# A change to a kernel

A Trainium2 kernel in Tile for eight cores. Each change is traced through the code before it is run; then its result is given, and at the end why.

## The inputs

From the reference program:

~~~python
kernel_name = 'mk_adaln_d1_jaxref_r4_0504c2'
~~~

The reference program's inputs, by name, type and shape, before any split over the cores:

~~~text
L0_attn_x: bfloat16 [2, 2048, 256]
L0_attn_w_attn: bfloat16 [256, 2056]
L0_attn_w_proj: bfloat16 [1024, 256]
L0_attn_ln_w: bfloat16 [64]
L0_ffn_Wr: bfloat16 [8, 256]
L0_ffn_W1: bfloat16 [8, 256, 1024]
L0_ffn_b1: bfloat16 [8, 1024]
L0_ffn_W2: bfloat16 [8, 1024, 256]
L0_ffn_b2: bfloat16 [8, 256]
L0_ffn_fw1: bfloat16 [256, 1024]
L0_ffn_fb1: bfloat16 [1024]
L0_ffn_fw2: bfloat16 [1024, 256]
L0_ffn_fb2: bfloat16 [256]
L0_c: bfloat16 [2, 256]
L0_wmod: bfloat16 [256, 1536]
~~~

## The kernel

This version passes the check below. Parts that the changes do not touch are left out, as marked.

~~~python
import math
import numpy as np
import concourse.bass as bass
from concourse import mybir
from concourse.act_sets import SETS
from concourse.kernels.custom_comms.operand import DstId, remote_transfer
from concourse.libnrt import PhysicalAddress, get_dma_mask_from_physical, logical_to_physical_core_id
F32 = mybir.dt.float32
BF16 = mybir.dt.bfloat16
U32 = mybir.dt.uint32
ALU = mybir.AluOpType
ACTF = mybir.ActivationFunctionType
AX = mybir.AxisListType
T = 2048
D = 256
NC4 = 4
E = 8
I = 1024
SLOT = 64
BIG = 1000.0
def input_shard_spec():
    return {"L0_attn_x": ("core_a", None, None), "L0_c": ("core_a", None)}
def _bf16(a):
    import ml_dtypes
    return np.asarray(a, dtype=np.float32).astype(ml_dtypes.bfloat16)
def _rope_tables():
    d = 64
    div = (2.0 * np.pi / float(T) ** (np.arange(0, d, 2, dtype=np.float32) / d)).astype(np.float32)
    ang = np.arange(T, dtype=np.float32)[:, None] * div[None, :]
    sin = np.repeat(np.sin(ang), 2, axis=-1).astype(np.float32)
    cos = np.repeat(np.cos(ang), 2, axis=-1).astype(np.float32)
    sgn = np.where(np.arange(d) % 2 == 0, -1.0, 1.0)
    cosT = np.concatenate([cos.T, cos.T], 0)
    sinT = np.concatenate([(sin * sgn).T, (sin * sgn).T], 0)
    return cosT, sinT
def _mean_free_basis():
    n = 64
    u = np.zeros((n, n))
    for k in range(1, n):
        u[k] = math.sqrt(2.0 / n) * np.cos(math.pi * (np.arange(n) + 0.5) * k / n)
    return u
NARMS = 512
LN_EXP_SET = next(i for i, s in enumerate(SETS) if s.name == "natural_log_exp_and_others")
# ... lines 44 to 56 left out
def kernel(tc, ins, outs):
# ... lines 58 to 62 left out
    c_in, wmod = ins["L0_c"], ins["L0_wmod"]
# ... lines 64 to 67 left out
    cos_d = nc.inline_tensor(_bf16(cosT), name="cosT")
    sin_d = nc.inline_tensor(_bf16(sinT), name="sinT")
    U = _mean_free_basis()
# ... lines 71 to 73 left out
    ub_d = nc.inline_tensor(_bf16(ublk), name="ublk")
# ... lines 75 to 83 left out
    cf = np.concatenate([np.eye(128), tri, np.ones((128, 128)), np.tile(np.arange(64.0), (128, 1)), np.tile(BIG + np.arange(64.0), (128, 1))], 1).astype(np.float32)
    smalls = np.concatenate([sqs, np.full((128, 1), 1e-5), np.full((128, 1), math.e), np.full((128, 1), -0.5)], 1).astype(np.float32)
    sm_d = nc.inline_tensor(smalls, name="smalls")
    cf_d = nc.inline_tensor(cf, name="cf32")
    NCF = cf.shape[1]
    from contextlib import ExitStack
    with ExitStack() as st:
        const = st.enter_context(tc.tile_pool(name="const", bufs=1))
        wk = st.enter_context(tc.tile_pool(name="wk", bufs=2))
        sm = st.enter_context(tc.tile_pool(name="sm", bufs=4))
        pS = st.enter_context(tc.tile_pool(name="pS", bufs=4, space=bass.MemoryType.PSUM))
        pacc = st.enter_context(tc.tile_pool(name="pacc", bufs=2, space=bass.MemoryType.PSUM))
        pm_ = st.enter_context(tc.tile_pool(name="pm", bufs=2, space=bass.MemoryType.PSUM))
        att = ExitStack()
        apool = att.enter_context(tc.tile_pool(name="apool", bufs=5))
        ap1 = att.enter_context(tc.tile_pool(name="ap1", bufs=1))
        def sbank():
            return pS.tile([128, 512], F32, name="sb", tag="sb")
        def yacc(cols=512):
            return pacc.tile([128, cols], F32, name="yacc", tag="yacc")
        def acc(cols=512, dt=F32):
            return pm_.tile([128, cols], dt, name="acc", tag="acc")
        nc.scalar.add_instruction(mybir.InstLoadActFuncSet(act_func_set_id=LN_EXP_SET, name=nc.get_next_instruction_name(), ins=[], outs=[]))
        cfs = const.tile([128, NCF], F32, name="cfs")
        smc = const.tile([128, 4], F32, name="smc")
        cbs = const.tile([128, 256], BF16, name="cbs")
        identb = const.tile([128, 128], BF16, name="identb_s")
        ubs = const.tile([128, 128], BF16, name="ubs")
        cT = const.tile([128, 2], BF16, name="cT")
        wmod_s = ap1.tile([128, 2, 1536], BF16, name="wmod_s")
        xs = ap1.tile([128, 16, D], BF16, name="xs")
        wqk = ap1.tile([128, 2, 6, 64], BF16, name="wqk")
        wsw = ap1.tile([128, 2, 6, 64], BF16, name="wsw")
        wv0 = ap1.tile([128, 2, 128], BF16, name="wv0")
        wv = ap1.tile([128, 2, 130], BF16, name="wv")
        coss = ap1.tile([128, T], BF16, name="coss")
        sins = ap1.tile([128, T], BF16, name="sins")
        wp0 = ap1.tile([128, 4, 2, D], BF16, name="wp0")
        wpp = const.tile([128, 8, D], BF16, name="wpp")
        lnw = const.tile([128, 1], F32, name="lnw")
        lnwb = const.tile([128, 1], BF16, name="lnwb")
        xown = const.tile([128, 4, D], BF16, name="xown")
        wr0 = const.tile([8, D], BF16, name="wr0")
        b2s = const.tile([8, D], BF16, name="b2s")
        b1b = const.tile([64, 128], BF16, name="b1b")
        b1s = const.tile([128, E, 8], F32, name="b1s")
        w1s = const.tile([128, E, 2, I], BF16, name="w1s")
        w2s = const.tile([128, E, 8, D], BF16, name="w2s")
        xr = x[0].rearrange("(n p) d -> p n d", p=128)
        wmr = wmod.rearrange("(k p) n -> p k n", p=128)
        war = w_attn.rearrange("(k p) n -> p k n", p=128)
        nc.sync.dma_start(out=xs[:, 0:4, :], in_=xr[:, 0:4, :])
        nc.scalar.dma_start(out=cT[:], in_=c_in[0].rearrange("(k p) -> p k", p=128))
        nc.scalar.dma_start(out=wmod_s[:, :, 0:512], in_=wmr[:, :, 0:512])
        nc.scalar.dma_start(out=ubs[:], in_=ub_d[:, :])
        nc.sync.dma_start(out=smc[:], in_=sm_d[:, :])
        nc.sync.dma_start(out=identb[:], in_=ident_d[:, :])
        nc.sync.dma_start(out=wqk[:, :, 4:6, :].rearrange("p k h d -> p k (h d)"), in_=war[:, :, bass.ds(j * 128 + 1024, 128)])
        for kt in range(2):
            for a in range(2):
                nc.sync.dma_start(out=wqk[:, kt, 2 * a:2 * a + 2, :],
                                  in_=war[:, kt, bass.ds(j * 256, 256)].rearrange("p (v a d) -> p a v d", v=2, a=2)[:, a])
        nc.sync.dma_start(out=wv0[:], in_=war[:, :, bass.ds(j * 128 + 1536, 128)])
        nc.sync.dma_start(out=wv[:, :, 128:130], in_=war[:, :, bass.ds(j * 2 + 2048, 2)])
        nc.sync.dma_start(out=coss[:, 0:1024], in_=cos_d[:, 0:1024])
        nc.sync.dma_start(out=sins[:, 0:1024], in_=sin_d[:, 0:1024])
        nc.sync.dma_start(out=xs[:, 4:8, :], in_=xr[:, 4:8, :])
        nc.sync.dma_start(out=cfs[:], in_=cf_d[:, :])
        nc.sync.dma_start(out=cbs[:], in_=cb_d[:, :])
        nc.sync.dma_start(out=wmod_s[:, :, 512:1536], in_=wmr[:, :, 512:1536])
        nc.sync.dma_start(out=xs[:, 8:12, :], in_=xr[:, 8:12, :])
        nc.sync.dma_start(out=coss[:, 1024:2048], in_=cos_d[:, 1024:2048])
        nc.sync.dma_start(out=sins[:, 1024:2048], in_=sin_d[:, 1024:2048])
        nc.sync.dma_start(out=xs[:, 12:16, :], in_=xr[:, 12:16, :])
        for s in range(2):
            nc.sync.dma_start(out=lnwb[64 * s:64 * s + 64, :], in_=ln_w.rearrange("(p o) -> p o", o=1))
        for s in range(4):
            src = w_proj[s * 256:s * 256 + 256, :].rearrange("(v q d) n -> v d q n", v=2, q=2)
            for v in range(2):
                nc.sync.dma_start(out=wp0[64 * v:64 * v + 64, s, :, :], in_=src[v])
        xown_r = x[0].rearrange("(c q) d -> q c d", q=512)
        nc.sync.dma_start(out=xown[:], in_=xown_r[bass.ds(j * 128, 128), :, :])
        nc.sync.dma_start(out=wr0[:], in_=Wr[:, :])
        nc.sync.dma_start(out=b2s[:], in_=b2[:, :])
        nc.sync.dma_start(out=b1b[:], in_=b1.rearrange("e (m p) -> (e m) p", p=128))
        for e in range(E):
            nc.sync.dma_start(out=w1s[:, e, :, :], in_=W1[e].rearrange("(k p) n -> p k n", p=128))
            nc.sync.dma_start(out=w2s[:, e, :, :], in_=W2[e].rearrange("(m p) n -> p m n", p=128))
        ident_f = cfs[:, 0:128]
        tri_f = cfs[:, 128:256]
        ones_f = cfs[:, 256:384]
# ... lines 175 to 182 left out
        sg = const.tile([128, 2], F32, name="sg")
        sil = const.tile([128, 2], BF16, name="sil")
        silb = ap1.tile([128, 2, 128], BF16, name="silb")
# ... lines 186 to 190 left out
        modc = const.tile([128, 8], F32, name="modc")
        gates = const.tile([128, 2, D], F32, name="gates")
        def mod_half(hf):
            pm = acc(4)
            for i in range(4):
                m = 6 * hf + i
                for kt in range(2):
                    nc.tensor.matmul(pm[:, i:i + 1], lhsT=wmod_s[:, kt, m * 128:(m + 1) * 128], rhs=sil[:, kt:kt + 1],
                                     start=(kt == 0), stop=(kt == 1))
            nc.vector.tensor_copy(modc[:, 4 * hf:4 * hf + 2], pm[:, 0:2])
            nc.vector.tensor_scalar_add(modc[:, 4 * hf + 2:4 * hf + 4], pm[:, 2:4], 1.0)
        def gate_rows():
            for i, m in enumerate((2, 5)):
                pg = acc(D)
                for kt in range(2):
                    nc.tensor.matmul(pg[:], lhsT=silb[:, kt, :], rhs=wmod_s[:, kt, m * D:(m + 1) * D],
                                     start=(kt == 0), stop=(kt == 1))
                yield
                sgn = wk.tile([128, D], F32, name="sgn")
                gv = gates[:, i, :]
                nc.vector.tensor_copy(gv, pg[:])
                nc.vector.tensor_scalar(sgn[:], gv, 0.0, 2.0, ALU.is_ge, ALU.mult)
                nc.vector.scalar_tensor_tensor(gv, gv, -1.0, gv, ALU.mult, ALU.max)
                nc.vector.tensor_scalar_max(gv, gv, 0.25)
                nc.vector.scalar_tensor_tensor(gv, sgn[:], -1.0, gv, ALU.add, ALU.mult)
                load["D"] += 1500
                yield
        wvT = ap1.tile([128, 256], BF16, name="wvT")
        def qkv_weights():
            nc.gpsimd.tensor_copy(wsw[:, :, :, 0::2], wqk[:, :, :, 1::2])
            nc.gpsimd.tensor_copy(wsw[:, :, :, 1::2], wqk[:, :, :, 0::2])
            pt = acc(256, BF16)
            for kt in range(2):
                nc.tensor.transpose(pt[:, kt * 128:kt * 128 + 128], wv0[:, kt, :], identb[:])
            nc.vector.tensor_copy(wvT[:], pt[:])
            pv = acc(256)
            for kt in range(2):
                nc.tensor.matmul(pv[:, kt * 128:kt * 128 + 128], lhsT=wvT[:, kt * 128:kt * 128 + 128], rhs=ubs[:], start=True, stop=True)
            nc.vector.tensor_copy(wv[:, :, 0:128], pv[:].rearrange("p (k n) -> p k n", k=2))
        hT = ap1.tile([128, 2, T], BF16, name="hT")
        qT = ap1.tile([128, 3, T], BF16, name="qT")
        vs = ap1.tile([128, 16, 2, 64], BF16, name="vs")
        run = const.tile([128, 2], F32, name="run")
        nc.vector.memset(run[:], 0.0)
        load = {"A": 0.0, "D": 0.0, "P": 0.0}
        def ln_qkv(c):
            yield
            mv = sm.tile([128, 4, 2], F32, name="mv")
            bs = sm.tile([128, 4, 6], F32, name="bs")
# ... lines 240 to 246 left out
            rs = sm.tile([128, 4], F32, name="rs")
            nc.scalar.activation(rs[:], mv[:, :, 1], ACTF.Ln, bias=eps5)
            nc.scalar.activation(rs[:], rs[:], ACTF.Exp, scale=-0.5)
            load["A"] += 300
            yield
            yield
            xn = wk.tile([128, 4, D], BF16, name="xn")
# ... lines 254 to 256 left out
            yield
            pt = acc(1024, BF16)
            for kt in range(2):
                for i in range(4):
                    nc.tensor.transpose(pt[:, kt * 512 + i * 128:kt * 512 + i * 128 + 128], xn[:, i, kt * 128:kt * 128 + 128], identb[:])
            yield
            for kt in range(2):
                nc.scalar.activation(hT[:, kt, c * 512:c * 512 + 512], pt[:, kt * 512:kt * 512 + 512], ACTF.Identity,
                                     bias=modc[:, kt:kt + 1], scale=modc[:, 2 + kt:3 + kt])
                load["A"] += 664
            yield
            cs = slice(c * 512, c * 512 + 512)
            pz = acc(8)
            pzr = pz[:].rearrange("p (i n) -> p i n", i=4)
            for i in range(4):
                for kt in range(2):
                    lh = hT[:, kt, c * 512 + i * 128:c * 512 + i * 128 + 128]
                    nc.tensor.matmul(pzr[:, i, :], lhsT=lh, rhs=wv[:, kt, 128:130], start=(kt == 0), stop=(kt == 1))
            yield
            z = sm.tile([128, 4, 2], F32, name="z")
            az = sm.tile([128, 4, 2], F32, name="az")
            lg = sm.tile([128, 8, 2], F32, name="lg")
            nc.vector.tensor_scalar_add(z[:], pzr[:, :, :], 6.906768)
            nc.vector.scalar_tensor_tensor(az[:], z[:], -1.0, z[:], ALU.mult, ALU.max)
            yield
            late = []
            for m in (2, 0, 1):
                pq = [acc(), acc()]
                for w_i, w in ((1, wsw), (0, wqk)):
                    for kt in range(2):
                        nc.tensor.matmul(pq[w_i][:], lhsT=w[:, kt, 2 * m:2 * m + 2, :].rearrange("p h d -> p (h d)"),
                                         rhs=hT[:, kt, cs], start=(kt == 0), stop=(kt == 1))
                yield
                if m == 2:
                    nc.scalar.activation(az[:], az[:], ACTF.Exp, scale=-1.0)
                    nc.scalar.activation(az[:], az[:], ACTF.Ln, bias=1.0)
                    load["A"] += 200
                t2 = wk.tile([128, 512], BF16, name="t2")
                m1 = wk.tile([128, 512], BF16, name="m1")
                nc.scalar.copy(t2[:], pq[1][:])
                nc.vector.tensor_mul(m1[:], pq[0][:], coss[:, cs])
                nc.gpsimd.tensor_mul(t2[:], t2[:], sins[:, cs])
                load["A"] += 478
                load["D"] += 602 + 335
                load["P"] += 1107
                for m_, m1_, t2_ in late:
                    nc.vector.tensor_add(qT[:, m_, cs], m1_[:], t2_[:])
                late = [(m, m1, t2)]
                if m == 0:
                    nc.vector.scalar_tensor_tensor(lg[:, 0:4, :], z[:], 0.0, az[:], ALU.min, ALU.subtract)
                    nc.vector.tensor_copy(lg[:, 4, :], run[:])
                    for i in range(3):
                        nc.vector.tensor_add(lg[:, 5 + i, :], lg[:, 4 + i, :], lg[:, i, :])
                    nc.vector.tensor_add(run[:], lg[:, 7, :], lg[:, 3, :])
                    load["D"] += 450
                yield
            pv, pG = acc(), acc(8)
            pvr = pv[:].rearrange("p (i n) -> p i n", i=4)
            nc.tensor.matmul(pG[:], lhsT=tri_f, rhs=lg[:, 0:4, :].rearrange("p a b -> p (a b)"), start=True, stop=False)
            nc.tensor.matmul(pG[:], lhsT=ones_f, rhs=lg[:, 4:8, :].rearrange("p a b -> p (a b)"), start=False, stop=True)
            for i in range(4):
                for kt in range(2):
                    lh = hT[:, kt, c * 512 + i * 128:c * 512 + i * 128 + 128]
                    nc.tensor.matmul(pvr[:, i, :], lhsT=lh, rhs=wv[:, kt, 0:128], start=(kt == 0), stop=(kt == 1))
            yield
            wdec = sm.tile([128, 4, 2], F32, name="wdec")
            nc.scalar.activation(wdec[:].rearrange("p a b -> p (a b)"), pG[:], ACTF.Exp, scale=-1.0)
            load["A"] += 100
            for m_, m1_, t2_ in late:
                nc.vector.tensor_add(qT[:, m_, cs], m1_[:], t2_[:])
            for i in range(4):
                nc.vector.tensor_mul(vs[:, 4 * c + i, :, :], pvr[:, i, :].rearrange("p (v d) -> p v d", v=2),
                                     wdec[:, i, :].unsqueeze(2).broadcast_to([128, 2, 64]))
            nc.vector.tensor_copy(vs[:, 4 * c:4 * c + 4, :, 0], wdec[:])
            load["D"] += 900
            yield
        yrecv = [const.tile([128, 4, 2, 128], BF16, name=f"yrecv{c}") for c in range(4)]
        sq_n = [0]
        ysends = {}
        def s_mm(c, p, si):
            off = max(0, si - 4 * c) * 128
            pss = [sbank(), sbank()]
            for h in range(2):
                hp = slice(64 * h, 64 * h + 64)
                nc.tensor.matmul(pss[h][:, off:], lhsT=qT[hp, 2, si * 128:si * 128 + 128],
                                 rhs=qT[hp, p, c * 512 + off:c * 512 + 512], start=True, stop=True)
            return c, p, si, off, pss, apool.tile([128, 2, 512], BF16, name="at", bufs=8)
        def squares(unit):
            c, p, si, off, pss, at = unit
            f = (512 - off) / 512
            for h in range(2):
# ... lines 348 to 353 left out
                else:
                    s0 = apool.tile([128, 512], BF16, name="s0", bufs=4)
# ... lines 356 to 367 left out
        acs, sent, step_no = {}, {}, [0]
        def av(unit):
            c, p, si, off, _, at = unit
            first, last = si == 4 * c, si == (4 * c - 1 if c else 3)
            if first:
                acs[c, p] = yacc()
            for h in range(2):
                nc.tensor.matmul(acs[c, p][64 * h:64 * h + 64, off:], lhsT=vs[:, si, h, :], rhs=at[:, h, off:],
                                 start=first, stop=last, skip_group_check=True)
            return last
        def norm(cc, c, p):
            yield
            if p == 0:
                ysends[c] = apool.tile([128, 4, 2, 128], BF16, name="ysend", bufs=2)
            ysend, ac = ysends[c], acs[c, p]
            sq = wk.tile([128, 512], BF16, name="sq")
            nc.scalar.activation(sq[:], ac[:], ACTF.Square, scale=sqscale)
            load["A"] += 571
            yield
            pV = acc()
            nc.tensor.matmul(pV[:], lhsT=ohead_b, rhs=sq[:], start=True, stop=True)
            yield
            r = wk.tile([128, 512], F32, name="r")
            nc.scalar.activation(r[:], pV[:], ACTF.Ln)
            nc.scalar.activation(r[:], r[:], ACTF.Exp, scale=-0.5)
            load["A"] += 998
            yield
            yield
            nc.vector.tensor_mul(ysend[:, 0:4, p, :], ac[:].rearrange("p (s t) -> p s t", s=4), r[:].rearrange("p (s t) -> p s t", s=4))
            load["D"] += 602
            yield
            if p == 1:
                yield
                exchange(cc, c)
                sent[c] = step_no[0]
                yield
        def exchange(cc, c):
            ysend, recv = ysends[c], cc.sems[c]
            for arm in tc.SwitchCoreId([mybir.EngineType.Pool], n=NARMS):
                cc.remote_dma_fused([
                    remote_transfer(
                        dst_ids=[DstId(rid=pa.rid, pnc=pa.pnc)], dma_engine_mask=mask, remote_sem=recv.sem,
                        src=ysend[:, t % 4, :, :], dst=yrecv[c][:, arm.logical % 4, :, :])
                    for t, pa, mask in group_writes(arm)
                ])
            cc.wait_inc(recv, 16, acquire=[yrecv[c][:]])
        def proj_weights():
            yield
            nc.vector.tensor_copy(lnw[:], lnwb[:])
            ul = ap1.tile([128, 128], BF16, name="ul")
            nc.vector.tensor_scalar_mul(ul[:], ubs[:], lnw[:])
            yield
            for sp in range(0, 8, 2):
                pws = [acc(D), acc(D)]
                for i in range(2):
                    nc.tensor.matmul(pws[i][:], lhsT=ul[:], rhs=wp0[:, sp // 2, i, :], start=True, stop=True)
                yield
                for i in range(2):
                    nc.vector.tensor_mul(wpp[:, sp + i, :], pws[i][:], gates[:, 0, :])
                load["D"] += 670
                yield
        wrT = const.tile([128, 2, 8], F32, name="wrT")
        b2g = const.tile([8, D], BF16, name="b2g")
        def router_weights():
            pr, pb = acc(16, BF16), acc(64, BF16)
            for kt in range(2):
                nc.tensor.transpose(pr[:, kt * 8:kt * 8 + 8], wr0[:, kt * 128:kt * 128 + 128], identb[0:8, 0:8])
            nc.tensor.transpose(pb[:], b1b[:], identb[0:64, 0:64])
            yield
            nc.vector.tensor_copy(wrT[:].rearrange("p a b -> p (a b)"), pr[:])
            nc.vector.tensor_mul(b2g[:], b2s[:], gates[0:8, 1, :])
            nc.vector.tensor_copy(b1s[:].rearrange("p a b -> p (a b)"), pb[:])
            yield
        x1 = const.tile([128, 4, D], F32, name="x1")
        xg = const.tile([128, 2, E, 4, SLOT], BF16, name="xg")
        selw = const.tile([128, 4, E, SLOT], BF16, name="selw")
        wtT = const.tile([8, 4, 128], BF16, name="wtT")
        def token_tile(c):
            pp = acc(D)
            for sp in range(8):
                nc.tensor.matmul(pp[:], lhsT=yrecv[c][:, sp // 2, sp % 2, :], rhs=wpp[:, sp, :], start=(sp == 0), stop=(sp == 7))
            yield
            nc.vector.tensor_add(x1[:, c, :], pp[:], xown[:, c, :])
            bs = sm.tile([128, 6], F32, name="bs2")
            mv = sm.tile([128, 2], F32, name="mv2")
            nc.vector.bn_stats(bs[:], x1[:, c, :])
            nc.vector.bn_aggr(mv[:], bs[:])
            rs = sm.tile([128, 1], F32, name="rs2")
# ... lines 456 to 469 left out
            xnf = wk.tile([128, D], F32, name="xnf")
            xnb = wk.tile([128, D], BF16, name="xnb")
# ... lines 472 to 479 left out
            h2T = wk.tile([128, 2, 128], F32, name="h2T")
# ... lines 481 to 488 left out
            lgt = sm.tile([128, 8], F32, name="lgt")
            nc.vector.tensor_copy(lgt[:], pl[:])
            top = sm.tile([128, 8], F32, name="top")
            idx = sm.tile([128, 8], U32, name="idx")
            nc.vector.max(top[:], lgt[:])
            nc.vector.max_index(idx[:], top[:], lgt[:])
            w12 = sm.tile([128, 2], F32, name="w12")
            ex = sm.tile([128, 1], F32, name="ex")
# ... lines 497 to 501 left out
            oh = sm.tile([128, 2, 8], F32, name="oh")
            nc.vector.tensor_tensor(oh[:], iota64[:, 0:8].unsqueeze(1).broadcast_to([128, 2, 8]),
                                    idx[:, 0:2].unsqueeze(2).broadcast_to([128, 2, 8]), ALU.is_equal)
            match = sm.tile([128, 8], BF16, name="match")
# ... lines 506 to 511 left out
            slot = sm.tile([128, 8], F32, name="slot")
            nc.vector.scalar_tensor_tensor(slot[:], match[:], BIG, pos[:], ALU.mult, ALU.add)
            sel = wk.tile([128, E, SLOT], BF16, name="sel")
# ... lines 515 to 519 left out
            ohw = sm.tile([128, 2, 8], F32, name="ohw")
            nc.vector.tensor_mul(ohw[:], oh[:], w12[:].unsqueeze(2).broadcast_to([128, 2, 8]))
            wtb = sm.tile([128, 8], BF16, name="wtb")
# ... lines 523 to 532 left out
            for kt in range(2):
                src = pgx[kt][:].rearrange("p (e s) -> p e s", e=E)
                if kt:
                    nc.scalar.activation(xg[:, kt, :, c, :], src, ACTF.Identity, bias=modc[:, 4 + kt:5 + kt], scale=modc[:, 6 + kt:7 + kt])
                else:
                    nc.vector.tensor_scalar(xg[:, kt, :, c, :], src, modc[:, 6 + kt:7 + kt], modc[:, 4 + kt:5 + kt], ALU.mult, ALU.add)
            nc.vector.tensor_mul(selw[:, c, :, :], sel[:], wtb[:].unsqueeze(2).broadcast_to([128, E, SLOT]))
            load["D"] += 1500
            load["A"] += 664
            yield
        def sel_transposes(ct):
            for eh in range(2):
                pst = sbank()
                for e in range(4 * eh, 4 * eh + 4):
                    for tau in range(2):
                        nc.tensor.matmul(pst[64 * tau:64 * tau + 64, e % 4 * 128:e % 4 * 128 + 128], lhsT=selw[:, 2 * ct + tau, e, :], rhs=identb[:],
                                         start=True, stop=True)
                nc.vector.tensor_copy(swT[:, ct, 4 * eh:4 * eh + 4, :].rearrange("p e t -> p (e t)"), pst[:])
        def expert1(e, ct):
            phs = [sbank(), sbank()]
            for hm in range(2):
                for m in range(4):
                    for kt in range(2):
                        nc.tensor.matmul(phs[hm][:, m * 128:m * 128 + 128], lhsT=w1s[:, e, kt, (4 * hm + m) * 128:(4 * hm + m) * 128 + 128],
                                         rhs=xg[:, kt, e, 2 * ct:2 * ct + 2, :].rearrange("p i s -> p (i s)"), start=(kt == 0), stop=(kt == 1))
            return phs
        def gelus(e, ct, phs):
            hb = moe.tile([128, 4, 128], F32, name="hb", bufs=3)
            nc.vector.tensor_add(hb[:], phs[0][:].rearrange("p (m s) -> p m s", m=4),
                                 b1s[:, e, 0:4].unsqueeze(2).broadcast_to([128, 4, 128]))
            nc.scalar.activation(gT[:, e, 0:4, ct * 128:ct * 128 + 128], hb[:], ACTF.Gelu)
            for m in range(4, 8):
                nc.scalar.activation(gT[:, e, m, ct * 128:ct * 128 + 128], phs[1][:, m * 128 - 512:m * 128 - 384], ACTF.Gelu, bias=b1s[:, e, m:m + 1])
        def expert2(e, ct):
            py = yacc(D)
            for m in range(8):
                nc.tensor.matmul(py[:], lhsT=gT[:, e, m, ct * 128:ct * 128 + 128], rhs=w2s[:, e, m, :], start=(m == 0), stop=(m == 7))
            return py
        def combine_start(ct):
            pcs = [acc(D) for _ in range(2)]
            for tau in range(2):
                nc.tensor.matmul(pcs[tau][:], lhsT=wtT[:, 2 * ct + tau, :], rhs=b2g[:], start=True, stop=False)
            return pcs
        def combine_add(ct, e, pcs):
            for tau in range(2):
                hp = slice(64 * tau, 64 * tau + 64)
                nc.tensor.matmul(pcs[tau][:], lhsT=swT[hp, ct, e, :], rhs=Y[hp, e, ct, :], start=False, stop=(e == E - 1))
        def combine_end(ct, pcs):
            for tau in range(2):
                nc.vector.tensor_add(obuf[:, 2 * ct + tau, :], pcs[tau][:], x1[:, 2 * ct + tau, :])
        def send_out(ct):
            with tc.collective(replica_groups=group, shared_outs=[every[ct][:]], sems=1) as cc:
                (recv,) = cc.sems
                inc = cc.remote_dma_broadcast_einops(every[ct][:], obuf[:, 2 * ct:2 * ct + 2, :], remote_sem=recv, repeat="R p c d -> S p R c d")
                cc.wait_inc(recv, inc, acquire=[every[ct][:]])
            for b in range(2):
                for k in range(2):
                    t0 = 512 * (2 * ct + k)
                    nc.sync.dma_start(out=out[b, t0:t0 + 512, :].rearrange("(j p) d -> p j d", p=128), in_=every[ct][:, 4 * b:4 * b + 4, k, :])
        def pump(g):
            return next(g, 0) is None and (next(g, 0) is None)
        def drain(*gens):
            gens = list(gens)
            while gens:
                gens = [g for g in gens if pump(g)]
        ET = mybir.EngineType
        order = {ET.PE, ET.Activation, ET.DVE, ET.Pool}
        with tc.manual_schedule(engines=order):
            g0, g1 = ln_qkv(0), ln_qkv(1)
            for _ in range(3):
                pump(g0)
            mod_half(0)
            qkv_weights()
            pump(g0)
            pump(g1)
            while pump(g0):
                pump(g1)
            drain(g1)
            mod_half(1)
        with tc.collective(replica_groups=group, shared_outs=[y[:] for y in yrecv], sems=4, alternate_barrier_sems=True) as cc:
            with tc.manual_schedule(engines=order):
                lnq = {2: ln_qkv(2), 3: ln_qkv(3)}
                bg = [(None, lnq[2]), (None, gate_rows()), (None, proj_weights()), (None, router_weights()), (None, lnq[3]),
                      (0, token_tile(0)), (1, token_tile(1)), (2, token_tile(2))]
                units = [(c, p, si) for c in range(NC4) for p in range(2) for si in list(range(4 * c, 4 * c + 4)) + list(range(4 * c))]
                pending, norms, active = [], [], []
                def ready(item):
                    return item[0] is None or (item[0] in sent and step_no[0] >= sent[item[0]] + 4)
                for g in range(0, len(units), 2):
                    step_no[0] += 1
                    c = units[g][0]
                    while lnq.get(c) in active:
                        if not pump(lnq[c]):
                            active.remove(lnq[c])
                    cur = [s_mm(*u) for u in units[g:g + 2]]
                    pending.append(cur)
                    fresh = []
                    if len(pending) > 2:
                        for u in pending.pop(0):
                            if av(u):
                                fresh.append(norm(cc, u[0], u[1]))
                    while len(active) < 2 and bg and ready(bg[0]):
                        active.append(bg.pop(0)[1])
                    now = norms + active
                    live = [w for w in now if next(w, 0) is None]
                    for u in cur:
                        squares(u)
                    live = [w for w in live if next(w, 0) is None]
                    norms = [w for w in norms if w not in now or w in live] + fresh
                    active = [w for w in active if w in live]
                for cur in pending:
                    for u in cur:
                        if av(u):
                            norms.append(norm(cc, u[0], u[1]))
                drain(*norms)
                drain(*active)
                for item in bg:
                    drain(item[1])
        att.close()
        moe = st.enter_context(tc.tile_pool(name="moe", bufs=1, reuse_waits="tile"))
        swT = moe.tile([128, 2, E, 128], BF16, name="swT")
        gT = moe.tile([128, E, 8, 256], BF16, name="gT")
        Y = moe.tile([128, E, 2, D], BF16, name="Y")
        obuf = moe.tile([128, 4, D], BF16, name="obuf")
        every = moe.tile([128, 8, 2, D], BF16, name="every0"), moe.tile([128, 8, 2, D], BF16, name="every1")
        with tc.manual_schedule(engines=order):
            tt3 = token_tile(3)
            todo = [(ct, e) for ct in range(2) for e in range(E)]
            pcs = None
            sel_transposes(0)
            for n in range(len(todo) + 1):
                if n < len(todo):
                    ct, e = todo[n]
                    if n == E:
                        drain(tt3)
                        sel_transposes(1)
                    phs = expert1(e, ct)
                if n:
                    ct2, e2 = todo[n - 1]
                    py = expert2(e2, ct2)
                if n < len(todo):
                    gelus(e, ct, phs)
                if n:
                    nc.vector.tensor_mul(Y[:, e2, ct2, :], py[:], gates[:, 1, :])
                    if ct2 == 0 and e2 == E - 1:
                        pcs = combine_start(0)
                        for e_ in range(E):
                            combine_add(0, e_, pcs)
                        combine_end(0, pcs)
                        send_out(0)
                        pcs = combine_start(1)
                    elif ct2 == 1 and e2:
                        combine_add(1, e2 - 1, pcs)
                if 2 <= n < E:
                    pump(tt3)
                    pump(tt3)
            combine_add(1, E - 1, pcs)
            combine_end(1, pcs)
            send_out(1)
~~~

## The check

Each version is built for the chip and then run in the instruction-level simulator with its race detector on. The run must end, and the outputs must be finite and agree with the reference within bounds. A version can fail by a data race, a semaphore race, a deadlock, NaN or inf, wrong values, a read of memory that it has not written, or a refusal by the build. The simulator fills memory that was never written with NaN and refuses most reads of bytes that still belong to an earlier tile. Tile gives a tile its slot at its first write; tiles of one tag take their slots in the order in which the code first writes them, while other ready work may be reordered; a deadlock over slots is found when the kernel is built.

## Change 1, to the kernel above

~~~diff
--- before.py
+++ after.py
@@ -106,14 +106,18 @@
         nc.scalar.add_instruction(mybir.InstLoadActFuncSet(act_func_set_id=LN_EXP_SET, name=nc.get_next_instruction_name(), ins=[], outs=[]))
         cfs = const.tile([128, NCF], F32, name="cfs")
         smc = const.tile([128, 4], F32, name="smc")
+        smg = const.tile([128, 1], F32, name="smg")
         cbs = const.tile([128, 256], BF16, name="cbs")
         identb = const.tile([128, 128], BF16, name="identb_s")
         ubs = const.tile([128, 128], BF16, name="ubs")
         cT = const.tile([128, 2], BF16, name="cT")
         wmod_s = ap1.tile([128, 2, 1536], BF16, name="wmod_s")
         xs = ap1.tile([128, 16, D], BF16, name="xs")
-        wqk = ap1.tile([128, 2, 6, 64], BF16, name="wqk")
-        wsw = ap1.tile([128, 2, 6, 64], BF16, name="wsw")
+        wq = ap1.tile([128, 2, 2, 2, 64], BF16, name="wq")
+        wk0 = ap1.tile([128, 2, 128], BF16, name="wk0")
+        wqs = ap1.tile([128, 2, 2, 128], BF16, name="wqs")
+        wks = ap1.tile([128, 2, 128], BF16, name="wks")
+        wqp = ap1.tile([128, 2, 2, 128], BF16, name="wqp")
         wv0 = ap1.tile([128, 2, 128], BF16, name="wv0")
         wv = ap1.tile([128, 2, 130], BF16, name="wv")
         coss = ap1.tile([128, T], BF16, name="coss")
@@ -133,28 +137,28 @@
         wmr = wmod.rearrange("(k p) n -> p k n", p=128)
         war = w_attn.rearrange("(k p) n -> p k n", p=128)
         nc.sync.dma_start(out=xs[:, 0:4, :], in_=xr[:, 0:4, :])
-        nc.scalar.dma_start(out=cT[:], in_=c_in[0].rearrange("(k p) -> p k", p=128))
-        nc.scalar.dma_start(out=wmod_s[:, :, 0:512], in_=wmr[:, :, 0:512])
-        nc.scalar.dma_start(out=ubs[:], in_=ub_d[:, :])
         nc.sync.dma_start(out=smc[:], in_=sm_d[:, :])
+        nc.sync.dma_start(out=cT[:], in_=c_in[0].rearrange("(k p) -> p k", p=128))
         nc.sync.dma_start(out=identb[:], in_=ident_d[:, :])
-        nc.sync.dma_start(out=wqk[:, :, 4:6, :].rearrange("p k h d -> p k (h d)"), in_=war[:, :, bass.ds(j * 128 + 1024, 128)])
-        for kt in range(2):
-            for a in range(2):
-                nc.sync.dma_start(out=wqk[:, kt, 2 * a:2 * a + 2, :],
-                                  in_=war[:, kt, bass.ds(j * 256, 256)].rearrange("p (v a d) -> p a v d", v=2, a=2)[:, a])
-        nc.sync.dma_start(out=wv0[:], in_=war[:, :, bass.ds(j * 128 + 1536, 128)])
-        nc.sync.dma_start(out=wv[:, :, 128:130], in_=war[:, :, bass.ds(j * 2 + 2048, 2)])
-        nc.sync.dma_start(out=coss[:, 0:1024], in_=cos_d[:, 0:1024])
-        nc.sync.dma_start(out=sins[:, 0:1024], in_=sin_d[:, 0:1024])
+        nc.sync.dma_start(out=wmod_s[:, :, 0:512], in_=wmr[:, :, 0:512])
+        ja = nc.scalar.partition_id() % 4
+        nc.scalar.dma_start(out=wk0[:], in_=war[:, :, bass.ds(ja * 128 + 1024, 128)])
+        nc.scalar.dma_start(out=wq[:].rearrange("p k v a d -> p k (v a d)"), in_=war[:, :, bass.ds(ja * 256, 256)])
+        nc.scalar.dma_start(out=wv[:, :, 128:130], in_=war[:, :, bass.ds(ja * 2 + 2048, 2)])
+        nc.scalar.dma_start(out=wv0[:], in_=war[:, :, bass.ds(ja * 128 + 1536, 128)])
+        nc.sync.dma_start(out=ubs[:], in_=ub_d[:, :])
+        nc.sync.dma_start(out=coss[:, 0:512], in_=cos_d[:, 0:512])
+        nc.sync.dma_start(out=sins[:, 0:512], in_=sin_d[:, 0:512])
+        nc.sync.dma_start(out=cfs[:], in_=cf_d[:, :])
         nc.sync.dma_start(out=xs[:, 4:8, :], in_=xr[:, 4:8, :])
-        nc.sync.dma_start(out=cfs[:], in_=cf_d[:, :])
+        nc.sync.dma_start(out=coss[:, 512:1024], in_=cos_d[:, 512:1024])
+        nc.sync.dma_start(out=sins[:, 512:1024], in_=sin_d[:, 512:1024])
         nc.sync.dma_start(out=cbs[:], in_=cb_d[:, :])
-        nc.sync.dma_start(out=wmod_s[:, :, 512:1536], in_=wmr[:, :, 512:1536])
         nc.sync.dma_start(out=xs[:, 8:12, :], in_=xr[:, 8:12, :])
         nc.sync.dma_start(out=coss[:, 1024:2048], in_=cos_d[:, 1024:2048])
         nc.sync.dma_start(out=sins[:, 1024:2048], in_=sin_d[:, 1024:2048])
         nc.sync.dma_start(out=xs[:, 12:16, :], in_=xr[:, 12:16, :])
+        nc.sync.dma_start(out=wmod_s[:, :, 512:1536], in_=wmr[:, :, 512:1536])
         for s in range(2):
             nc.sync.dma_start(out=lnwb[64 * s:64 * s + 64, :], in_=ln_w.rearrange("(p o) -> p o", o=1))
         for s in range(4):
@@ -216,9 +220,14 @@
                 load["D"] += 1500
                 yield
         wvT = ap1.tile([128, 256], BF16, name="wvT")
-        def qkv_weights():
-            nc.gpsimd.tensor_copy(wsw[:, :, :, 0::2], wqk[:, :, :, 1::2])
-            nc.gpsimd.tensor_copy(wsw[:, :, :, 1::2], wqk[:, :, :, 0::2])
+        def swap_weights():
+            nc.gpsimd.tensor_copy(wks[:, :, 0::2], wk0[:, :, 1::2])
+            nc.gpsimd.tensor_copy(wks[:, :, 1::2], wk0[:, :, 0::2])
+            for q in range(2):
+                nc.gpsimd.tensor_copy(wqp[:, :, q, :].rearrange("p k (v d) -> p k v d", v=2), wq[:, :, :, q, :])
+            nc.gpsimd.tensor_copy(wqs[:, :, :, 0::2], wqp[:, :, :, 1::2])
+            nc.gpsimd.tensor_copy(wqs[:, :, :, 1::2], wqp[:, :, :, 0::2])
+        def v_weights():
             pt = acc(256, BF16)
             for kt in range(2):
                 nc.tensor.transpose(pt[:, kt * 128:kt * 128 + 128], wv0[:, kt, :], identb[:])
@@ -227,11 +236,10 @@
             for kt in range(2):
                 nc.tensor.matmul(pv[:, kt * 128:kt * 128 + 128], lhsT=wvT[:, kt * 128:kt * 128 + 128], rhs=ubs[:], start=True, stop=True)
             nc.vector.tensor_copy(wv[:, :, 0:128], pv[:].rearrange("p (k n) -> p k n", k=2))
-        hT = ap1.tile([128, 2, T], BF16, name="hT")
         qT = ap1.tile([128, 3, T], BF16, name="qT")
         vs = ap1.tile([128, 16, 2, 64], BF16, name="vs")
-        run = const.tile([128, 2], F32, name="run")
-        nc.vector.memset(run[:], 0.0)
+        run = [const.tile([128, 2], F32, name=f"run{i}") for i in range(2)]
+        nc.vector.memset(run[0][:], 0.0)
         load = {"A": 0.0, "D": 0.0, "P": 0.0}
         def ln_qkv(c):
             yield
@@ -260,8 +268,9 @@
                 for i in range(4):
                     nc.tensor.transpose(pt[:, kt * 512 + i * 128:kt * 512 + i * 128 + 128], xn[:, i, kt * 128:kt * 128 + 128], identb[:])
             yield
-            for kt in range(2):
-                nc.scalar.activation(hT[:, kt, c * 512:c * 512 + 512], pt[:, kt * 512:kt * 512 + 512], ACTF.Identity,
+            hT = apool.tile([128, 2, 512], BF16, name="hT", bufs=3)
+            for kt in range(2):
+                nc.scalar.activation(hT[:, kt, :], pt[:, kt * 512:kt * 512 + 512], ACTF.Identity,
                                      bias=modc[:, kt:kt + 1], scale=modc[:, 2 + kt:3 + kt])
                 load["A"] += 664
             yield
@@ -270,22 +279,23 @@
             pzr = pz[:].rearrange("p (i n) -> p i n", i=4)
             for i in range(4):
                 for kt in range(2):
-                    lh = hT[:, kt, c * 512 + i * 128:c * 512 + i * 128 + 128]
+                    lh = hT[:, kt, i * 128:i * 128 + 128]
                     nc.tensor.matmul(pzr[:, i, :], lhsT=lh, rhs=wv[:, kt, 128:130], start=(kt == 0), stop=(kt == 1))
             yield
             z = sm.tile([128, 4, 2], F32, name="z")
             az = sm.tile([128, 4, 2], F32, name="az")
-            lg = sm.tile([128, 8, 2], F32, name="lg")
+            lg = sm.tile([128, 4, 2], F32, name="lg")
             nc.vector.tensor_scalar_add(z[:], pzr[:, :, :], 6.906768)
             nc.vector.scalar_tensor_tensor(az[:], z[:], -1.0, z[:], ALU.mult, ALU.max)
             yield
             late = []
             for m in (2, 0, 1):
                 pq = [acc(), acc()]
-                for w_i, w in ((1, wsw), (0, wqk)):
+                for w_i in (1, 0):
                     for kt in range(2):
-                        nc.tensor.matmul(pq[w_i][:], lhsT=w[:, kt, 2 * m:2 * m + 2, :].rearrange("p h d -> p (h d)"),
-                                         rhs=hT[:, kt, cs], start=(kt == 0), stop=(kt == 1))
+                        w = (wk0, wks)[w_i][:, kt, :] if m == 2 else (wqp, wqs)[w_i][:, kt, m, :]
+                        nc.tensor.matmul(pq[w_i][:], lhsT=w,
+                                         rhs=hT[:, kt, :], start=(kt == 0), stop=(kt == 1))
                 yield
                 if m == 2:
                     nc.scalar.activation(az[:], az[:], ACTF.Exp, scale=-1.0)
@@ -304,19 +314,17 @@
                 late = [(m, m1, t2)]
                 if m == 0:
                     nc.vector.scalar_tensor_tensor(lg[:, 0:4, :], z[:], 0.0, az[:], ALU.min, ALU.subtract)
-                    nc.vector.tensor_copy(lg[:, 4, :], run[:])
-                    for i in range(3):
-                        nc.vector.tensor_add(lg[:, 5 + i, :], lg[:, 4 + i, :], lg[:, i, :])
-                    nc.vector.tensor_add(run[:], lg[:, 7, :], lg[:, 3, :])
-                    load["D"] += 450
+                    load["D"] += 80
                 yield
             pv, pG = acc(), acc(8)
             pvr = pv[:].rearrange("p (i n) -> p i n", i=4)
-            nc.tensor.matmul(pG[:], lhsT=tri_f, rhs=lg[:, 0:4, :].rearrange("p a b -> p (a b)"), start=True, stop=False)
-            nc.tensor.matmul(pG[:], lhsT=ones_f, rhs=lg[:, 4:8, :].rearrange("p a b -> p (a b)"), start=False, stop=True)
+            nc.tensor.matmul(pG[:], lhsT=tri_f, rhs=lg[:].rearrange("p a b -> p (a b)"), start=True, stop=False)
+            for i in range(3):
+                nc.tensor.matmul(pG[:, 2 * i + 2:8], lhsT=ones_f, rhs=lg[:, i:i + 1, :].broadcast_to([128, 3 - i, 2]), start=False, stop=False)
+            nc.tensor.matmul(pG[:], lhsT=ones_f, rhs=run[c % 2][:].unsqueeze(1).broadcast_to([128, 4, 2]), start=False, stop=True)
             for i in range(4):
                 for kt in range(2):
-                    lh = hT[:, kt, c * 512 + i * 128:c * 512 + i * 128 + 128]
+                    lh = hT[:, kt, i * 128:i * 128 + 128]
                     nc.tensor.matmul(pvr[:, i, :], lhsT=lh, rhs=wv[:, kt, 0:128], start=(kt == 0), stop=(kt == 1))
             yield
             wdec = sm.tile([128, 4, 2], F32, name="wdec")
@@ -328,6 +336,9 @@
                 nc.vector.tensor_mul(vs[:, 4 * c + i, :, :], pvr[:, i, :].rearrange("p (v d) -> p v d", v=2),
                                      wdec[:, i, :].unsqueeze(2).broadcast_to([128, 2, 64]))
             nc.vector.tensor_copy(vs[:, 4 * c:4 * c + 4, :, 0], wdec[:])
+            lsum = sm.tile([128, 2], F32, name="lsum")
+            nc.vector.tensor_reduce(lsum[:], lg[:].rearrange("p a b -> p b a"), axis=AX.X, op=ALU.add)
+            nc.vector.tensor_add(run[1 - c % 2][:], run[c % 2][:], lsum[:])
             load["D"] += 900
             yield
         yrecv = [const.tile([128, 4, 2, 128], BF16, name=f"yrecv{c}") for c in range(4)]
@@ -392,15 +403,13 @@
             nc.scalar.activation(r[:], r[:], ACTF.Exp, scale=-0.5)
             load["A"] += 998
             yield
-            yield
             nc.vector.tensor_mul(ysend[:, 0:4, p, :], ac[:].rearrange("p (s t) -> p s t", s=4), r[:].rearrange("p (s t) -> p s t", s=4))
             load["D"] += 602
             yield
             if p == 1:
-                yield
                 exchange(cc, c)
                 sent[c] = step_no[0]
-                yield
+            yield
         def exchange(cc, c):
             ysend, recv = ysends[c], cc.sems[c]
             for arm in tc.SwitchCoreId([mybir.EngineType.Pool], n=NARMS):
@@ -438,6 +447,13 @@
             nc.vector.tensor_mul(b2g[:], b2s[:], gates[0:8, 1, :])
             nc.vector.tensor_copy(b1s[:].rearrange("p a b -> p (a b)"), pb[:])
             yield
+        def weights_later():
+            mod_half(1)
+            yield
+            yield
+            yield from gate_rows()
+            yield from proj_weights()
+            yield from router_weights()
         x1 = const.tile([128, 4, D], F32, name="x1")
         xg = const.tile([128, 2, E, 4, SLOT], BF16, name="xg")
         selw = const.tile([128, 4, E, SLOT], BF16, name="selw")
@@ -542,7 +558,7 @@
             yield
         def sel_transposes(ct):
             for eh in range(2):
-                pst = sbank()
+                pst = acc()
                 for e in range(4 * eh, 4 * eh + 4):
                     for tau in range(2):
                         nc.tensor.matmul(pst[64 * tau:64 * tau + 64, e % 4 * 128:e % 4 * 128 + 128], lhsT=selw[:, 2 * ct + tau, e, :], rhs=identb[:],
@@ -598,21 +614,22 @@
         ET = mybir.EngineType
         order = {ET.PE, ET.Activation, ET.DVE, ET.Pool}
         with tc.manual_schedule(engines=order):
+            swap_weights()
             g0, g1 = ln_qkv(0), ln_qkv(1)
-            for _ in range(3):
+            for i in range(4):
                 pump(g0)
-            mod_half(0)
-            qkv_weights()
-            pump(g0)
-            pump(g1)
+                if i == 1:
+                    mod_half(0)
+            n = 0
             while pump(g0):
+                n += 1
+                if n == 3:
+                    v_weights()
                 pump(g1)
-            drain(g1)
-            mod_half(1)
         with tc.collective(replica_groups=group, shared_outs=[y[:] for y in yrecv], sems=4, alternate_barrier_sems=True) as cc:
             with tc.manual_schedule(engines=order):
-                lnq = {2: ln_qkv(2), 3: ln_qkv(3)}
-                bg = [(None, lnq[2]), (None, gate_rows()), (None, proj_weights()), (None, router_weights()), (None, lnq[3]),
+                lnq = {1: g1, 2: ln_qkv(2), 3: ln_qkv(3)}
+                bg = [(None, g1), (None, lnq[2]), (None, lnq[3]), (None, weights_later()),
                       (0, token_tile(0)), (1, token_tile(1)), (2, token_tile(2))]
                 units = [(c, p, si) for c in range(NC4) for p in range(2) for si in list(range(4 * c, 4 * c + 4)) + list(range(4 * c))]
                 pending, norms, active = [], [], []
@@ -644,10 +661,12 @@
                     for u in cur:
                         if av(u):
                             norms.append(norm(cc, u[0], u[1]))
-                drain(*norms)
                 drain(*active)
                 for item in bg:
                     drain(item[1])
+                phs = [expert1(0, 0), expert1(1, 0)]
+                drain(*norms)
+                nc.scalar.activation(smg[:], smc[:, 1:2], ACTF.Gelu)
         att.close()
         moe = st.enter_context(tc.tile_pool(name="moe", bufs=1, reuse_waits="tile"))
         swT = moe.tile([128, 2, E, 128], BF16, name="swT")
@@ -657,33 +676,30 @@
         every = moe.tile([128, 8, 2, D], BF16, name="every0"), moe.tile([128, 8, 2, D], BF16, name="every1")
         with tc.manual_schedule(engines=order):
             tt3 = token_tile(3)
-            todo = [(ct, e) for ct in range(2) for e in range(E)]
-            pcs = None
+            todo = [(e, ct) for ct in range(2) for e in range(E)]
+            gelus(*todo[0], phs[0])
+            gelus(*todo[1], phs[1])
             sel_transposes(0)
-            for n in range(len(todo) + 1):
-                if n < len(todo):
-                    ct, e = todo[n]
-                    if n == E:
+            for n, (e, ct) in enumerate(todo):
+                py = expert2(e, ct)
+                if n + 2 < len(todo):
+                    if n + 2 == E:
                         drain(tt3)
-                        sel_transposes(1)
-                    phs = expert1(e, ct)
-                if n:
-                    ct2, e2 = todo[n - 1]
-                    py = expert2(e2, ct2)
-                if n < len(todo):
-                    gelus(e, ct, phs)
-                if n:
-                    nc.vector.tensor_mul(Y[:, e2, ct2, :], py[:], gates[:, 1, :])
-                    if ct2 == 0 and e2 == E - 1:
-                        pcs = combine_start(0)
-                        for e_ in range(E):
-                            combine_add(0, e_, pcs)
-                        combine_end(0, pcs)
-                        send_out(0)
-                        pcs = combine_start(1)
-                    elif ct2 == 1 and e2:
-                        combine_add(1, e2 - 1, pcs)
-                if 2 <= n < E:
+                    phs = expert1(*todo[n + 2])
+                nc.vector.tensor_mul(Y[:, e, ct, :], py[:], gates[:, 1, :])
+                if n + 2 < len(todo):
+                    gelus(*todo[n + 2], phs)
+                if n == E:
+                    pcs = combine_start(0)
+                    for e_ in range(E):
+                        combine_add(0, e_, pcs)
+                    combine_end(0, pcs)
+                    send_out(0)
+                    sel_transposes(1)
+                    pcs = combine_start(1)
+                elif n > E:
+                    combine_add(1, e - 1, pcs)
+                if 2 <= n < E - 2:
                     pump(tt3)
                     pump(tt3)
             combine_add(1, E - 1, pcs)
~~~

### Trace

1. The hunks in order.
 - Constants: adds `smg` [128,1]. `wqk`/`wsw` become `wq`, `wk0`, `wqs`, `wks`, `wqp`.
 - Loads: reordered. The q, k and v weights go on the ACT queue with `ja`.
 - `qkv_weights` splits into `swap_weights` (Pool) and `v_weights` (PE/DVE, tag `acc`).
 - `hT` becomes a per-chunk tile in `apool`, bufs=3. `run` becomes two tiles.
 - `ln_qkv`: new weight operands. The prefix sum moves into extra matmuls on `pG`, with `lsum` and `tensor_reduce` at the end.
 - `norm`: one yield fewer before the multiply and one fewer before `exchange`.
 - New `weights_later` chains `mod_half(1)`, `gate_rows`, `proj_weights` and `router_weights`.
 - `sel_transposes` takes `acc()` instead of `sbank()`.
 - The prologue no longer drains `g1`. `bg` becomes g1, lnq[2], lnq[3], weights_later, token tiles 0 to 2.
 - Tail: two early `expert1` calls and a Gelu into `smg`. The expert loop runs two ahead.

2. Weight names. `wq` holds (k, v, a, d). `wqp[:, :, q, :]` viewed as (v d) takes `wq[:, :, :, q, :]`, which is the old `[:, a]` selection into heads 2a and 2a+1. `wks` and `wqs` swap even and odd columns of `wk0` and `wqp`. Shapes [128,2,2,64] agree on both sides. `swap_weights()` is emitted before any generator advances, so every new operand has an earlier writer.

3. Gate prefix. Old `lg[:, 4+i]` was run plus the sum of lg[0..i-1]. New: for i=0, columns 2:8 (tiles 1, 2, 3) add lg0; for i=1, columns 4:8 add lg1; for i=2, columns 6:8 add lg2; then all eight columns add `run[c % 2]`. The sums are equal. The first matmul covers all eight columns with `start=True`, so the later partial-width ones accumulate: the Trainium skill's PSUM page says a matmul without `first_mm` adds where the bit is set. `run[1]` is written at the end of c=0, and c=1 reaches its `pG` step later. `run[0]` is overwritten by c=1 after c=0 has read it. Equal arithmetic, ordered by tile dependencies.

4. `v_weights()` at n == 3: can its two `acc` tiles deadlock with two held `pq` tiles of g0? Let h be the number of yields in the left-out part of `ln_qkv`. At worst `pq[1]` and `pq[0]` are unread. `nc.scalar.copy(t2[:], pq[1][:])` is on ACT and frees a slot without waiting for the DVE copy of `wvT`. The second tile can then reuse the slot that `wvT`'s copy frees. With slots taken from a free pool, no cycle closes. `mod_half(1)` inside `weights_later` has the same shape: of what lnq[3] and a norm can hold there, at most one tile is readable by DVE alone, so the other slot is free or is freed by ACT.

5. Yields of `ln_qkv`: 1 at the start, h hidden, 2 after `rs`, one each after xn, pt, hT, pz and z, 6 in the m loop, then pv and the final one. That is 16+h, so exhaustion comes on call 17+h. The passing code emitted six calls before `mod_half(0)`, and hT must come after it, so h is at least 1. In the new prologue `mod_half(0)` follows four calls, before hT. That part closes.

6. Background schedule. Each loop step calls `next` twice on every active generator. Step 1 fills `active` with g1 and lnq[2].
 - For h=1, g0 exhausts on call 18. Eight calls precede the while loop and four pumps succeed in it, so g1 enters with 8 calls done and 10 left.
 - Four steps give 8 calls. At step 5, c becomes 1 and `while lnq.get(c) in active` finishes g1. lnq[3] therefore enters at step 5.
 - For h=2, 3 and 4, g1 has 9, 10 and 9 calls left, with the same result.
 - lnq[2] entered at step 1 and exhausts in step ceil((17+h)/2): step 9 for h=1. `weights_later` enters at step 10.
 - lnq[3] started four steps after lnq[2], so it exhausts in step 13. One place in `active` is free at step 14.

7. Is `token_tile(0)` ready by step 14? The last unit of (0,1) is unit 7, in step 4. `len(pending) > 2` delays its `av` to step 6. `norm` starts in step 7 and runs: start, sq, pV, r, multiply, exchange. Calls 5 and 6 fall in step 9, so `sent[0] = 9`. `ready` needs `step_no[0] >= sent[item[0]] + 4`, which is 13. At step 14 it holds, and token_tile(0) joins `active` next to `weights_later`.

8. Where is `weights_later` then? Its calls: 1 is `mod_half(1)`, 2 is a bare yield, 3 to 6 are `gate_rows`, 7 is the first yield of `proj_weights`, 8 builds `ul`. Calls 9, 11, 13 and 15 issue the `pws` matmuls, and 10, 12, 14 and 16 run `nc.vector.tensor_mul(wpp[:, sp + i, :], ...)`. Steps 10 to 13 consume calls 1 to 8. In step 14, call 9 emits only the first matmuls.

9. Next in the same pass, `token_tile(0)` gets its first call. It opens with no yield: `pp = acc(D)` and then, for sp in 0..7, `nc.tensor.matmul(pp[:], lhsT=yrecv[c][:, sp // 2, sp % 2, :], rhs=wpp[:, sp, :], ...)`. No slice of `wpp` has a writer yet: the first two come with call 10, in the second half of step 14, and the last two with call 16, in step 17. These reads thus precede every write of `wpp` in code order. A dependency tracker that goes by access history has no earlier write to make them wait for.

10. Does a different h remove this? lnq[3] ends four steps after lnq[2] whatever h is, unless lnq[2] is forced at step 13. So tt0 enters when `weights_later` has done 8 calls. With lnq[2] forced at step 13 (h of 8 or more), `weights_later` starts at 13. lnq[3] would then have to last until step 20 for call 16 to be past, which needs h near 15. The seven left-out lines near the statistics and three near `xn` are not visible, but that many yields is unlikely. The old order differed: `proj_weights` came before lnq[3] in `bg`.

11. Could something else hold tt0 back? The fill line tests only `len(active) < 2 and bg and ready(bg[0])`, and `ready` looks only at `sent`. Nothing mentions `weights_later`. Later parts of the tile read `modc[:, 4:8]` and `wrT`; those details are partly left out and add nothing to the first failure.

12. Tail. `expert1(0,0)` and `expert1(1,0)` take all four `sb` banks. The `gelus` for both are emitted before the next `expert1`, and `sel_transposes` no longer needs `sb`. Token tiles 0 and 1 are drained before that, so `xg` for ct=0 is written. `smg` is written and never read. `combine_add(1, e - 1, ...)` for n > E covers e=0..6, and the final call covers 7. These close.

13. Weighing: the fault met first is the read of `wpp` by token_tile(0) at about step 14, before any write of it, fixed by emission order rather than by timing. It should surface as a read of memory never written; NaN in `x1` is the next most likely symptom, and a refusal by the build for a tile with no slot is a lesser one.

Verdict before the run: it reads memory that it has not written, or goes out of bounds (chance of passing: 6 in 100).

### Result

The version deadlocked.

~~~text
concourse.bass_interp.DeadlockException: Deadlock detected!
Tile acc_1577 (needed by I-1578, InstMatmult from kernel.py::464) is waiting for a slot of tag 'acc' (without tag= or offset=, a tile's tag is its name) of pool 'pm' (bufs=2); all of that tag's slots are held by acc_1573, acc_1574.
If the tiles on a line above must be live at the same time, raise bufs= for their tag or give some of them another tag.
Core 0, ins I-1579, InstMatmult from kernel.py::464 deadlocked waiting for instruction I-1578, InstMatmult from kernel.py::464 to start in instruction I-1579
Core 0, ins I-1580, InstMatmult from kernel.py::464 deadlocked waiting for instruction I-1579, InstMatmult from kernel.py::464 to start in instruction I-1580
Core 0, ins I-1594, InstTensorTensor from kernel.py::435 deadlocked waiting for instruction I-1578, InstMatmult from kernel.py::464 to complete in instruction I-1594
Core 0, ins I-1595, InstTensorTensor from kernel.py::435 deadlocked waiting for instruction I-1579, InstMatmult from kernel.py::464 to complete in instruction I-1595
Core 0, ins I-1595, InstTensorTensor from kernel.py::435 deadlocked waiting for instruction I-1594, InstTensorTe
~~~

## Trying a fix

Step 9 found this fault. `acc_1573` and `acc_1574` are the `pws` pair; their readers, I-1594 and I-1595 at line 435, wait to overwrite `wpp` behind I-1578 and I-1579 at line 464, which need `acc_1577`, token_tile(0)'s `pp`. The printed message is cut. Token tiles must wait for `weights_later`.

~~~diff
--- before.py
+++ after.py
@@ -630,10 +630,11 @@
             with tc.manual_schedule(engines=order):
                 lnq = {1: g1, 2: ln_qkv(2), 3: ln_qkv(3)}
-                bg = [(None, g1), (None, lnq[2]), (None, lnq[3]), (None, weights_later()),
+                wl = weights_later()
+                bg = [(None, g1), (None, lnq[2]), (None, lnq[3]), (None, wl),
                       (0, token_tile(0)), (1, token_tile(1)), (2, token_tile(2))]
                 units = [(c, p, si) for c in range(NC4) for p in range(2) for si in list(range(4 * c, 4 * c + 4)) + list(range(4 * c))]
                 pending, norms, active = [], [], []
                 def ready(item):
-                    return item[0] is None or (item[0] in sent and step_no[0] >= sent[item[0]] + 4)
+                    return item[0] is None or (wl not in active and item[0] in sent and step_no[0] >= sent[item[0]] + 4)
                 for g in range(0, len(units), 2):
                     step_no[0] += 1
~~~

`bg` is taken in order, so `wl` is active or exhausted when a token tile heads it. All writes of `wpp`, `gates`, `wrT` and `b1s` then precede their reads, and the `pws` readers no longer wait on `pp`. No tile is added. Token tile 0 likely enters near step 20, one step before tile 1, so their `acc` uses overlap differently in left-out lines; the rewritten tail could also hide a fault. Passing is still more likely. Chance of passing: 77 in 100.

The patched version passed the check.

The run confirms that the build orders all instructions and the outputs agree with the reference; the patched version was not run on a chip. The patch cures the order. It gives up the overlap of token tiles with `weights_later`, its router part included. Step 9 had found the early read of `wpp`, not the slot cycle, which the try's cause adds. Entry near step 20 was a guess resting on left-out yields.

## Why change 1 failed

Two rules decide the case: a tile waits for a free slot of its tag, and a write waits for reads of the same bytes emitted before it. The message shows both. Before the change, `proj_weights` took a place in `active` by about step 4 and emitted its last `wpp` multiply by about step 8, while `ready` held token tile 0 back until at least four steps after its exchange.

On a chip. The build stops while the instructions are being ordered, so no program exists and nothing reaches a chip.

The trace in hindsight. Steps 8 and 9 place the two generators correctly, but step 9 looked only for an earlier write of `wpp`. It did not ask what the later `tensor_mul` must wait for, nor where `pp = acc(D)` gets its slot.

Step 4 had cleared `mod_half(1)` against what lnq[3] and a norm can hold, and no step counted a token tile beside `proj_weights`. The printed code gives the count: `pm` has bufs=2, `pws` takes both and `pp` is the third. Step 13 therefore ranked the slot failure last, though that failure comes before the unwritten read can execute.

The patched version removes the early read as well as the cycle. Raising bufs, as the message suggests, would have left `wpp` read before its writes.

To carry over. When a change reorders generators that share a PSUM tag, write out, at each interleaving point, which tiles of the tag are live and what the instruction that frees each one waits for. A read emitted ahead of its producer makes the producer wait for the reader, which becomes a cycle if the reader needs a slot that only the producer's completion frees.
